# A change to a kernel

A Trainium2 kernel in Tile for eight cores. Each change is traced through the code before it is run; then its result is given, and at the end why.

## The inputs

From the reference program:

~~~python
kernel_name = 'mk_macaron_d1_jaxref_r8_a60bdd'
~~~

The reference program's inputs, by name, type and shape, before any split over the cores:

~~~text
L0_attn_x: bfloat16 [1, 2048, 128]
L0_attn_wq: bfloat16 [128, 128]
L0_attn_w_down: bfloat16 [128, 64]
L0_attn_wk_up: bfloat16 [64, 128]
L0_attn_wv_up: bfloat16 [64, 128]
L0_attn_wo: bfloat16 [128, 128]
L0_ffn_in_proj_w: bfloat16 [384, 128]
L0_ffn_in_proj_b: bfloat16 [384]
L0_ffn_out_proj_w: bfloat16 [128, 128]
L0_ffn_out_proj_b: bfloat16 [128]
L0_ffn_ln1_g: bfloat16 [128]
L0_ffn_ln1_b: bfloat16 [128]
L0_ffn_ln2_g: bfloat16 [128]
L0_ffn_ln2_b: bfloat16 [128]
L0_ffn_wg: bfloat16 [128, 8]
L0_ffn_w1: bfloat16 [8, 128, 512]
L0_ffn_b1: bfloat16 [8, 512]
L0_ffn_w2: bfloat16 [8, 512, 128]
L0_ffn_b2: bfloat16 [8, 128]
~~~

## The kernel

This version passes the check below. Parts that the changes do not touch are left out, as marked.

~~~python
import numpy as np
import ml_dtypes
import concourse.bass as bass
from concourse import mybir
from contextlib import ExitStack
BF = mybir.dt.bfloat16
F32 = mybir.dt.float32
U32 = mybir.dt.uint32
ALU = mybir.AluOpType
AF = mybir.ActivationFunctionType
ALL = [list(range(8))]
CORES = ("core_a", "core_b", "hbm")
LIMIT = 64.0
SCALE = float(1.0 / np.sqrt(np.float32(8.0)))
def input_shard_spec():
    return {
        "L0_ffn_w1": (CORES, None, None),
        "L0_ffn_w2": (CORES, None, None),
        "L0_ffn_b1": (CORES, None),
        "L0_ffn_b2": (CORES, None),
    }
def _shared_table():
    p = np.arange(128)
    ident = np.eye(128)
    center = np.eye(128) - 1.0 / 128
    both = []
    for j in (p % 4, p // 2 % 4):
        both.append(((j[:, None] == j[None]) & (p[:, None] < p[None])).astype(float))
        both.append((j[:, None] == np.arange(4)[None]).astype(float))
    perm = np.zeros((128, 128))
    perm[p, p // 8 * 8 + p % 4 * 2 + p // 4 % 2] = 1
    head = (p[:, None] // 8 % 8 == np.arange(8)[None]).astype(float)
    iota = np.tile(np.arange(8.0), (128, 1))
    return np.concatenate([ident, center, both[0], both[2], perm, both[1], both[3], head, iota], 1).astype(np.float32)
def _core_table():
    p = np.arange(128)
    inv = 1.0 / 10000.0 ** (np.arange(0, 8, 2, dtype=np.float32) / 8)
    freq = inv[(p % 8) // 2]
    out = np.zeros((8, 128, 896), np.float32)
    for c in range(8):
        for a in range(2):
            tok = ((4 * a + p % 4) * 256 + 32 * c + p // 4).astype(np.float32)
            ang = (tok[None] * freq[:, None]).astype(np.float32)
            out[c, :, a * 256 : a * 256 + 128] = np.cos(ang)
            out[c, :, a * 256 + 128 : a * 256 + 256] = np.sin(ang)
        out[c, 0, 512:640] = np.where(p // 16 > c, -1e30, 0.0)
        out[c, 64, 512:640] = out[c, 0, 512:640]
        for f, jj in enumerate((p % 4, p // 2 % 4)):
            for r in range(8):
                for j in range(4):
                    out[c, r * 4 + j, 640 + 128 * f : 768 + 128 * f] = (j < jj) | ((j == jj) & (r < c))
    return out
def kernel(tc, ins, outs):
    nc = tc.nc
    I = {k.replace("L0_ffn_", "").replace("L0_attn_", "a_"): v for k, v in ins.items()}
    out = outs[0]
    bf = ml_dtypes.bfloat16
    shared_d = nc.inline_tensor(_shared_table().astype(bf), name="shared_tab")
    core_d = nc.inline_tensor(_core_table().astype(bf), name="core_tab")
    E = mybir.EngineType
    with ExitStack() as es:
        es.enter_context(tc.manual_schedule(engines={E.PE, E.Activation, E.DVE, E.Pool}))
        wp = es.enter_context(tc.sbuf_pool(name="wp", bufs=1))
        sp = es.enter_context(tc.sbuf_pool(name="sp", bufs=2))
        pp = es.enter_context(tc.sbuf_pool(name="pp", bufs=10))
        early = es.enter_context(ExitStack())
        psP = early.enter_context(tc.psum_pool(name="psP", bufs=7))
        psW = early.enter_context(tc.psum_pool(name="psW", bufs=1))
        psS = psA = psM = None
        def W(shape, dt=BF, name=None):
            return wp.tile(shape, dt, name=name)
        def M(dt=F32, wide=True):
            n = 512 if dt == F32 else 1024
            if psS is None:
                return psP.tile([128, n], dt, name="p", tag="p")
            if wide:
                return psS.tile([128, 2 * n], dt, name="S", tag="S")
            return psM.tile([128, n], dt, name="m", tag="m")
        sh0, sh = W([128, 256], BF, "sh0"), W([128, 408], BF, "sh")
        nc.scalar.dma_start(out=sh0[:], in_=shared_d[:, 0:256])
        ident, center, perm = sh0[:, 0:128], sh0[:, 128:256], sh[:, 256:384]
        before = sh[:, 0:128], sh[:, 128:256]
        page = sh[:, 384:388], sh[:, 388:392]
        head, iota = sh[:, 392:400], sh[:, 400:408]
        wv_s, ow_s = W([128, 128], BF, "wv_s"), W([128, 128], BF, "ow_s")
        nc.scalar.dma_start(out=ow_s[:], in_=I["out_proj_w"][:, :])
        nc.scalar.dma_start(out=wv_s[:], in_=I["in_proj_w"][256:384, :])
        nc.scalar.dma_start(out=sh[:], in_=shared_d[:, 256:664])
        w1_s, w2_s = W([128, 512], BF, "w1_s"), W([128, 4, 128], BF, "w2_s")
        nc.scalar.preload_act_table_set("natural_log_exp_and_others")
        pid = nc.sync.partition_id()
        xv = I["a_x"][0].rearrange("(a j r i) d -> r a i j d", a=2, r=8, i=32)
        x_in = []
        for a in range(2):
            t = W([128, 128], BF, f"x{a}")
            nc.sync.dma_start(out=t[:], in_=xv[bass.ds(pid, 1), a])
            x_in.append(t)
            if a == 0:
                nc.sync.dma_start(out=w1_s[:], in_=I["w1"][0])
                nc.sync.dma_start(out=w2_s[:], in_=I["w2"][0].rearrange("(f p) k -> p f k", p=128))
        ct = W([128, 896], BF, "ct")
        nc.sync.dma_start(out=ct[:], in_=core_d[bass.ds(pid, 1)].rearrange("o p f -> (o p) f"))
        maskK, prior = ct[:, 512:640], (ct[:, 640:768], ct[:, 768:896])
        rowsO, rowsG, rowsB = (W([128, 128], BF, "rows" + n) for n in "OGB")
        for t in (rowsO, rowsG, rowsB):
            nc.vector.memset(t[:], 0.0)
        nc.gpsimd.dma_start(out=rowsO[0:1, :], in_=I["in_proj_b"][256:384].unsqueeze(0))
        nc.gpsimd.dma_start(out=rowsO[1:2, :], in_=I["out_proj_b"][:].unsqueeze(0))
        nc.gpsimd.dma_start(out=rowsG[0:1, :], in_=I["ln1_g"][:].unsqueeze(0))
        nc.gpsimd.dma_start(out=rowsG[1:2, :], in_=I["ln1_b"][:].unsqueeze(0))
        nc.gpsimd.dma_start(out=rowsB[0:4, :], in_=I["b1"][0].rearrange("(f p) -> f p", p=128))
        nc.gpsimd.dma_start(out=rowsB[4:5, :], in_=I["b2"][:, :])
        nc.gpsimd.dma_start(out=rowsB[5:6, :], in_=I["ln2_g"][:].unsqueeze(0))
        nc.gpsimd.dma_start(out=rowsB[6:7, :], in_=I["ln2_b"][:].unsqueeze(0))
        eps = W([128, 1], F32, "eps")
        nc.vector.memset(eps[:], 1e-5)
        mhalf = W([128, 1], F32, "mhalf")
        nc.vector.memset(mhalf[:], -0.5)
        warm_s = W([128, 512], BF, "warm_s")
        nc.vector.memset(warm_s[:], 0.0)
        ones = W([128, 128], BF, "ones")
        nc.vector.memset(ones[:], 1.0)
        onesH = W([128, 4, 32], BF, "onesH")
        nc.vector.memset(onesH[:], 0.0)
        for hh in range(4):
            nc.vector.memset(onesH[:, hh, 8 * hh : 8 * hh + 8], 1.0)
        wg_s = W([128, 8], BF, "wg_s")
        nc.sync.dma_start(out=wg_s[:], in_=I["wg"][:, :])
        wq_s, wd_s = W([128, 128], BF, "wq_s"), W([128, 64], BF, "wd_s")
        wkv_s, wo_s = W([64, 2, 128], BF, "wkv_s"), W([128, 128], BF, "wo_s")
        nc.sync.dma_start(out=wd_s[:], in_=I["a_w_down"][:, :])
        nc.sync.dma_start(out=wkv_s[:, 0, :], in_=I["a_wk_up"][:, :])
        nc.sync.dma_start(out=wkv_s[:, 1, :], in_=I["a_wv_up"][:, :])
        nc.sync.dma_start(out=wq_s[:], in_=I["a_wq"][:, :])
        nc.sync.dma_start(out=wo_s[:], in_=I["a_wo"][:, :])
        W12all = W([128, 8, 128], BF, "W12all")
        b12all = W([128, 128], BF, "b12all")
        Call = [[W([128, 8], BF, f"C{f}{a}") for a in range(2)] for f in range(2)]
        Kall = [W([128, 8, 128], BF, f"K{a}") for a in range(2)]
        Vall = [W([128, 8, 128], BF, f"V{a}") for a in range(2)]
        Fall = [W([64, 8, 2, 128], BF, f"F{a}") for a in range(3)]
        nc.gpsimd.memset(b12all[:].bitcast(F32), 0.0)
        for f in range(2):
            for a in range(2):
                nc.vector.memset(Call[f][a][:], 0.0)
        ohT = [[W([128, 128], BF, f"ohT{f}{a}") for a in range(2)] for f in range(2)]
        for f in range(2):
            for a in range(2):
                nc.gpsimd.memset(ohT[f][a][:].bitcast(F32), 0.0)
        Bnd = W([128, 8, 4], BF, "Bnd")
        Call2 = [[None, None], [W([128, 8], BF, f"D{a}") for a in range(2)]]
        Fall2 = [W([64, 8, 2, 128], BF, f"H{a}") for a in range(2)]
        for a in range(2):
            nc.vector.memset(Call2[1][a][:], 0.0)
        shared_outs = [W12all, b12all, *Call[0], *Call[1], *Kall, *Vall, *Fall, Bnd, *Call2[1], *Fall2]
        cc = es.enter_context(
            tc.collective(replica_groups=ALL, shared_outs=[t[:] for t in shared_outs], sems=len(shared_outs))
        )
        sem_of = {id(t): cc.sems[n] for n, t in enumerate(shared_outs)}
        def gather(dst, src, pattern, to=None, **kw):
            s = sem_of[id(dst)]
            inc = 0
            for t, f in zip(to or [dst[:]], src if isinstance(src, list) else [src]):
                inc += cc.remote_dma_broadcast_einops(t, f, remote_sem=s, repeat=pattern, **kw)
            cc.wait_inc(s, inc, acquire=[dst[:]])
# ... lines 166 to 172 left out
        MC = W([128, 264], F32, "MC")
# ... lines 174 to 181 left out
        LT = W([128, 16], F32, "LT")
# ... lines 183 to 186 left out
        def row(rows, n):
            return ident[:, n : n + 1].to_broadcast([128, 128]), rows[:]
        w12, w12r, b12 = W([128, 128], BF, "w12"), W([128, 128], BF, "w12r"), W([1, 128], BF, "b12")
        colb = W([128, 1], BF, "colb")
# ... lines 191 to 194 left out
        def fold():
# ... lines 196 to 200 left out
            G = W([128, 128], F32, "G")
# ... lines 202 to 225 left out
        def logitw():
# ... lines 227 to 233 left out
            wgg = W([128, 8], F32, "wgg")
            nc.vector.tensor_scalar(wgg[:], wg_s[:], g1c, None, op0=ALU.mult)
            yield
            wgc_p = M()
# ... lines 238 to 303 left out
        def moments(src, nm):
            s6 = sp.tile([128, 6], F32, name="s6")
            nc.vector.bn_stats(s6[:], src)
            mv = sp.tile([128, 2], F32, name="mv" + nm)
            nc.vector.bn_aggr(mv[:], s6[:])
            return mv
        def rsqrt(mv, nm, pool):
            r = sp.tile([128, 1], F32, name="r" + nm)
            if pool:
                nc.gpsimd.tensor_tensor(r[:], mv[:, 1:2], eps[:], op=ALU.add)
                nc.gpsimd.tensor_tensor(r[:], r[:], mhalf[:], op=ALU.pow)
            else:
                nc.scalar.activation(r[:], mv[:, 1:2], AF.Ln, bias=eps[:])
                nc.scalar.activation(r[:], r[:], AF.Exp, scale=-0.5)
            return r[:]
        def ffn(f, a, xin, dst, shadow, pool):
            def m(dt=F32):
                return M(dt, wide=not shadow)
            def rstd(mv, nm, bit):
                return rsqrt(mv, nm, pool & bit)
            def copy(o, i):
                if shadow and f:
                    nc.vector.tensor_copy(o, i)
                else:
                    nc.scalar.copy(o, i)
            if f == 0:
                xT_p = m(BF)
                nc.tensor.transpose(xT_p[:, 0:128], xin, ident)
                xT = sp.tile([128, 128], F32, name="xT")
# ... lines 333 to 339 left out
                nc.tensor.matmul(z[:, 0:128], xT[:], M1[:, 0:128], start=True, stop=True)
            else:
                On = xin
                at_p, z = m(), None
                nc.tensor.matmul(at_p[:, 0:128], perm32[:], x1[a][:], start=True, stop=False)
                yield
# ... lines 346 to 357 left out
            u = sp.tile([128, 128], F32, name="u")
            nc.vector.scalar_tensor_tensor(u[:], z[:, 0:128], r0, (biasC if f else biasbc)[:], op0=ALU.mult, op1=ALU.add)
            yield 0
            ul = sp.tile([128, 8], F32, name="ul")
            lgs = sp.tile([128, 8], F32, name="lgs")
            n1b = sp.tile([128, 128], BF, name="n1b")
            n1 = sp.tile([128, 128], F32, name="n1")
            def router_u():
                nc.vector.scalar_tensor_tensor(ul[:], z[:, 128:136], r0, LT[:, 0:8], op0=ALU.mult, op1=ALU.add)
            def router():
                nc.vector.scalar_tensor_tensor(lgs[:], ul[:], r1, LT[:, 8:16], op0=ALU.mult, op1=ALU.add)
# ... lines 369 to 390 left out
            mx = sp.tile([128, 8], F32, name="mx")
            nc.vector.max(mx[:], lgs[:])
            yield 0
            ix = sp.tile([128, 8], U32, name="ix")
            nc.vector.max_index(ix[:], mx[:], lgs[:])
            yield
            yTb = sp.tile([128, 128], BF, name="yTb")
            nc.vector.tensor_copy(yTb[:], nT_p[:, 0:128])
            yield 0
            oh = sp.tile([128, 8], BF, name="oh")
            nc.vector.tensor_tensor(oh[:], iota32[:], ix[:, 0:1].to_broadcast([128, 8]), op=ALU.is_equal)
            nmx = sp.tile([128, 1], F32, name="nmx")
            nc.vector.tensor_scalar(nmx[:], mx[:, 0:1], -1.0, None, op0=ALU.mult)
            if not shadow:
                oh32 = sp.tile([128, 8], F32, name="oh32")
                nc.vector.tensor_tensor(oh32[:], iota32[:], ix[:, 0:1].to_broadcast([128, 8]), op=ALU.is_equal)
            yield
            def experts(h, P):
                nc.tensor.matmul(P, yTb[:], W12all[:, 4 * h : 4 * h + 4, :].rearrange("p e k -> p (e k)"), start=True, stop=True)
            cnt = M(wide=False)
            nc.tensor.matmul(cnt[0:4, 0:8], page[f], oh[:], start=True, stop=True)
            cs = sp.tile([4, 8], BF, name="cs")
# ... lines 413 to 418 left out
            if not shadow:
                P = []
                for h in range(2):
                    P.append(m()[:, 0:512])
                    experts(h, P[h])
                    yield 0
                P = [t.rearrange("p (e k) -> p e k", e=4) for t in P]
            pm = [sp.tile([128, 4, 128], BF, name=f"pm{h}") for h in range(2)]
            def chosen(h, P):
                nc.vector.tensor_tensor(
                    pm[h][:], P, oh[:, 4 * h : 4 * h + 4].unsqueeze(2).to_broadcast([128, 4, 128]), op=ALU.mult
                )
# ... lines 431 to 436 left out
            ex = sp.tile([128, 8], F32, name="ex")
            es_ = sp.tile([128, 1], F32, name="es_")
# ... lines 439 to 442 left out
            y1 = sp.tile([128, 128], F32, name="y1")
            nc.gpsimd.tensor_tensor(y1[:], n1[:], g1b, op=ALU.mult)
            nc.gpsimd.tensor_tensor(y1[:], y1[:], b1b, op=ALU.add)
            xb = sp.tile([128, 128], F32, name="xb")
            nc.gpsimd.tensor_tensor(xb[:], xin, b2h, op=ALU.add)
            gate = sp.tile([128, 1], F32, name="gate")
            nc.vector.reciprocal(gate[:], es_[:])
            og = sp.tile([128, 8], F32, name="og")
            nc.vector.tensor_tensor(og[:], oh[:], gate[:].to_broadcast([128, 8]), op=ALU.mult)
            yield
            if shadow:
                for h in range(2):
                    P = m()
# ... lines 456 to 463 left out
            if shadow:
                yield
                osel = sp.tile([128, 128], F32, name="osel")
                nc.vector.tensor_copy(osel[:], osel_p[:, 0:128])
                osel = osel[:]
            else:
                osel = osel_p[:, 0:128]
            yield
# ... lines 472 to 477 left out
            kj = sp.tile([128, 8], F32, name="kj")
            gk = sp.tile([128, 1], F32, name="gk")
            nc.vector.scalar_tensor_tensor(kj[:], loc[:, 0:8], 256.0, og[:], op0=ALU.is_lt, op1=ALU.mult, accum_out=gk[:])
            yield 0
            u2 = sp.tile([128, 128], F32, name="u2")
# ... lines 483 to 489 left out
            t = sp.tile([128, 128], F32, name="t")
# ... lines 491 to 494 left out
        def closing(a, On, dst, Call, unlag=lambda n, to=None: None):
            f = 1
            new = lambda shape, nm, dt=F32: sp.tile(shape, dt, name=nm)
# ... lines 498 to 500 left out
            pre = psM.tile([128, 4, 128], F32, name="m", tag="m")
# ... lines 502 to 506 left out
            raw = psA.tile([128, 4, 128], F32, name="acc", tag="acc")
# ... lines 508 to 511 left out
            def rs(var, nm, scale=1.0):
                r = new([128, 1], nm)
                nc.scalar.activation(r[:], var, AF.Ln, bias=eps[:], scale=scale)
                nc.scalar.activation(r[:], r[:], AF.Exp, scale=-0.5)
                return r[:]
            junk, ss = new([128, 128], "junk"), new([128, 2], "ss")
            nc.scalar.activation(junk[:], at[:, 0:128], AF.Square, accum_out=ss[:, 0:1])
            r0 = rs(ss[:, 0:1], "r0", 1 / 128)
            nc.scalar.copy(x2[a][:], raw)
            u, sq, ul = new([128, 128], "u"), new([128, 128], "sq"), new([128, 8], "ul")
            nc.vector.scalar_tensor_tensor(u[:], z[:, 0:128], r0, biasC[:], op0=ALU.mult, op1=ALU.add)
            nc.vector.scalar_tensor_tensor(ul[:], z[:, 128:136], r0, LT[:, 0:8], op0=ALU.mult, op1=ALU.add)
            nc.vector.scalar_tensor_tensor(sq[:], u[:], 1 / 128, u[:], op0=ALU.mult, op1=ALU.mult, accum_out=ss[:, 1:2])
            uT_p = M()
            nc.tensor.transpose(uT_p[:, 0:128], u[:], ident32[:])
            unlag(1, pre)
            r1, s1 = new([128, 1], "r1"), new([128, 1], "s1")
            nc.scalar.activation(s1[:], ss[:, 1:2], AF.Ln, bias=eps[:])
            nc.scalar.activation(r1[:], s1[:], AF.Exp, scale=-0.5)
            nc.scalar.activation(s1[:], s1[:], AF.Exp, scale=0.5)
            r1, s1 = r1[:], s1[:]
            ug, y1, xb = new([128, 128], "ug"), new([128, 128], "y1"), new([128, 128], "xb")
            nc.gpsimd.tensor_tensor(ug[:], u[:], g1b, op=ALU.mult)
            nc.gpsimd.tensor_tensor(y1[:], ug[:], r1.to_broadcast([128, 128]), op=ALU.mult)
            nc.gpsimd.tensor_tensor(y1[:], y1[:], b1b, op=ALU.add)
            nc.gpsimd.tensor_tensor(xb[:], x2[a][:], b2h, op=ALU.add)
            uTb = new([128, 128], "uTb", BF)
            nc.vector.tensor_copy(uTb[:], uT_p[:, 0:128])
            P = []
            for h in range(2):
                P.append(M()[:, 0:512])
                nc.tensor.matmul(
                    P[h], uTb[:], W12all[:, 4 * h : 4 * h + 4, :].rearrange("p e k -> p (e k)"), start=True, stop=True
                )
            P = [t.rearrange("p (e k) -> p e k", e=4) for t in P]
            lgs, mx, ix, nmx = new([128, 8], "lgs"), new([128, 8], "mx"), new([128, 8], "ix", U32), new([128, 1], "nmx")
            oh, oh32, ohs = new([128, 8], "oh", BF), new([128, 8], "oh32"), new([128, 8], "ohs", BF)
            nc.vector.scalar_tensor_tensor(lgs[:], ul[:], r1, LT[:, 8:16], op0=ALU.mult, op1=ALU.add)
            nc.vector.max(mx[:], lgs[:])
            nc.vector.max_index(ix[:], mx[:], lgs[:])
            nc.vector.tensor_scalar(nmx[:], mx[:, 0:1], -1.0, None, op0=ALU.mult)
            nc.vector.tensor_tensor(oh[:], iota32[:], ix[:, 0:1].to_broadcast([128, 8]), op=ALU.is_equal)
            nc.vector.tensor_tensor(oh32[:], iota32[:], ix[:, 0:1].to_broadcast([128, 8]), op=ALU.is_equal)
            nc.vector.tensor_scalar(ohs[:], oh32[:], s1, None, op0=ALU.mult)
            cnt = M(wide=False)
            nc.tensor.matmul(cnt[0:4, 0:8], page[f], oh[:], start=True, stop=True)
            cs = new([4, 8], "cs", BF)
            nc.vector.tensor_copy(cs[:], cnt[0:4, 0:8])
            gather(Call[a], cs[:], "R p f -> S (R p) f", to=[Call[a][0:32]])
            ohT_p = psA.tile([128, 4, 128], F32, name="acc", tag="acc")
            nc.tensor.matmul(ohT_p[0:8, 0, :], ohs[:], ident, start=True, stop=True)
            mvB = moments(y1[:], "B")
            pm0, pm1, pm2 = new([128, 4, 128], "pm0", BF), new([128, 128], "pm1", BF), new([128, 3, 128], "pm2", BF)
            for e in range(3):
                nc.scalar.mul(pm2[:, e, :], P[1][:, 1 + e, :], oh32[:, 5 + e : 6 + e])
                if e == 1:
                    nc.scalar.copy(ohT[f][a][0:8, :], ohT_p[0:8, 0, :])
            nc.vector.tensor_tensor(pm0[:], P[0], oh[:, 0:4].unsqueeze(2).to_broadcast([128, 4, 128]), op=ALU.mult)
            nc.vector.tensor_scalar(pm1[:], P[1][:, 0, :], oh32[:, 4:5], None, op0=ALU.mult)
            osel = M()[:, 0:128]
            nc.tensor.matmul(osel, ident, pm0[:, 0, :], start=True, stop=False)
            nc.tensor.matmul(osel, ohT[f][a][:], b12all[:], start=False, stop=False)
            for t in (pm0[:, 1, :], pm0[:, 2, :], pm0[:, 3, :], pm2[:, 0, :], pm2[:, 1, :], pm2[:, 2, :]):
                nc.tensor.matmul(osel, ident, t, start=False, stop=False)
            nc.tensor.matmul(osel, ident, pm1[:], start=False, stop=True)
            ex, es_, gate = new([128, 8], "ex"), new([128, 1], "es_"), new([128, 1], "gate")
            nc.scalar.activation(ex[:], lgs[:], AF.Exp, bias=nmx[:], accum_out=es_[:])
            rB = rs(mvB[:, 1:2], "rB")
            t, d = [new([128, 128], f"t{n}") for n in "AB"], [new([128, 128], f"d{n}") for n in "AB"]
            nc.vector.scalar_tensor_tensor(t[1][:], y1[:], mvB[:, 0:1], g2h, op0=ALU.subtract, op1=ALU.mult)
            nc.vector.tensor_tensor(es_[:], s1, es_[:], op=ALU.mult)
            nc.vector.reciprocal(gate[:], es_[:])
            loc = M(wide=False)
            nc.tensor.matmul(loc[:, 0:8], before[f], oh[:], start=True, stop=False)
            if a == 1:
                nc.tensor.matmul(loc[:, 0:8], ones[:], Call[0][:], start=False, stop=False)
            nc.tensor.matmul(loc[:, 0:8], prior[f], Call[a][:], start=False, stop=True)
            uA = new([128, 128], "uA")
            nc.vector.scalar_tensor_tensor(uA[:], osel, gate[:], y1[:], op0=ALU.mult, op1=ALU.add)
            mvA = moments(uA[:], "A")
            rA = rs(mvA[:, 1:2], "rA")
            nc.vector.tensor_scalar(t[1][:], t[1][:], rB, None, op0=ALU.mult)
            nc.vector.scalar_tensor_tensor(t[0][:], uA[:], mvA[:, 0:1], g2h, op0=ALU.subtract, op1=ALU.mult)
            nc.gpsimd.tensor_tensor(d[1][:], t[1][:], xb[:], op=ALU.add)
            kj, keep = new([128, 8], "kj"), new([128, 1], "keep")
            nc.vector.scalar_tensor_tensor(kj[:], loc[:, 0:8], 256.0, oh[:], op0=ALU.is_lt, op1=ALU.mult, accum_out=keep[:])
            nc.vector.scalar_tensor_tensor(d[0][:], t[0][:], rA, t[1][:], op0=ALU.mult, op1=ALU.subtract)
            nc.vector.scalar_tensor_tensor(dst, d[0][:], keep[:], d[1][:], op0=ALU.mult, op1=ALU.add)
            yield
        x1 = [W([128, 128], F32, f"x1{a}") for a in range(2)]
        x2 = [W([128, 128], F32, f"x2{a}") for a in range(2)]
        x1T = [W([128, 128], F32, f"x1T{a}") for a in range(2)]
        wo32, woMC = W([128, 128], F32, "wo32"), W([128, 264], F32, "woMC")
        biasC = W([128, 128], F32, "biasC")
        M1c, woC, woM1 = MC[:, 128:264], woMC[:, 0:128], woMC[:, 128:264]
        y3 = [W([128, 128], BF, f"y3{a}") for a in range(2)]
        kxs = [W([128, 128], BF, f"kx{a}") for a in range(2)]
        qxs = [W([128, 4, 32], BF, f"qx{a}") for a in range(2)]
        def qkv(a):
            xT_p = M()
            nc.tensor.transpose(xT_p[:, 0:128], x1[a][:], ident32[:])
            yield 0
            mv3 = moments(x1[a][:], "3")
            yield 0
            xnT = sp.tile([128, 128], BF, name="xnT")
            nc.vector.tensor_copy(xnT[:], xT_p[:, 0:128])
            yield
            r3 = rsqrt(mv3, "3", False)
            yield
            k_p, q_p = M(), M()
            for w in range(4):
                nc.tensor.matmul((k_p, q_p)[w // 2][:, w % 2 * 128 : w % 2 * 128 + 128], wqk[:, w, :], xnT[:], start=True, stop=True)
            v_p = M()
            nc.tensor.matmul(v_p[:, 0:128], xnT[:], wvv[:], start=True, stop=True)
            yield
            r3_p = M()
            nc.tensor.matmul(r3_p[:, 0:128], r3.to_broadcast([128, 128]), ident32[:], start=True, stop=True)
            r3row = r3_p[:, 0:128]
            yield
            cs_ = ct[:, a * 256 : a * 256 + 256]
            abk, ksum = sp.tile([128, 256], F32, name="abk"), sp.tile([128, 128], F32, name="ksum")
            nc.vector.tensor_tensor(abk[:], k_p[:, 0:256], cs_, op=ALU.mult)
            nc.vector.tensor_tensor(ksum[:], abk[:, 0:128], abk[:, 128:256], op=ALU.add)
            yield 0
            kx = kxs[a]
            nc.vector.tensor_tensor(kx[:], r3row, ksum[:], op=ALU.mult)
            gather(Kall[a], kx[:], "R p t -> S p R t")
            yield 0
            abq, qsum = sp.tile([128, 256], F32, name="abq"), sp.tile([128, 128], F32, name="qsum")
            nc.vector.tensor_tensor(abq[:], q_p[:, 0:256], cs_, op=ALU.mult)
            nc.vector.tensor_tensor(qsum[:], abq[:, 0:128], abq[:, 128:256], op=ALU.add)
            qx = qxs[a]
            perm = lambda ap: ap.rearrange("p (i j) -> p j i", j=4)
            nc.vector.tensor_tensor(qx[:], perm(r3row), perm(qsum[:]), op=ALU.mult)
            yield
            v = sp.tile([128, 128], BF, name="v")
            nc.scalar.mul(v[:], v_p[:, 0:128], r3)
            gather(Vall[a], v[:], "R (i jh) f -> S (R i) jh f", sizes={"jh": 8, "i": 16})
            for gl in range(2):
                yield 0
                if gl and a == 0:
                    for hh in range(4):
                        nc.scalar.mul(Qf[a][:, 1, hh, :], qx[:].rearrange("p j i -> p (j i)"), head32[:, 4 + hh : 5 + hh])
                    continue
                nc.vector.tensor_tensor(
                    Qf[a][:, gl, :, :],
                    qx[:].rearrange("p j i -> p (j i)").unsqueeze(1).to_broadcast([128, 4, 128]),
                    head[:, 4 * gl : 4 * gl + 4].unsqueeze(2).to_broadcast([128, 4, 128]),
                    op=ALU.mult,
                )
            yield
            flat = Vp[a][:].rearrange("p x g h c -> p (x g) (h c)")
            vsrc = Vall[a][:].rearrange("p x (g c) -> p (x g) c", g=4)
            for hh in range(4):
                nc.vector.tensor_copy(flat[:, :, 40 * hh : 40 * hh + 8], vsrc[:, :, 8 * hh : 8 * hh + 8])
            yield
        def plan(a):
            blocks = [(b, j, h) for b in range(a + 1) for j in range(4) for h in range(2)]
            units, two = [], []
            for blk in blocks:
                b, j, h = blk
                nj = 4 - j if b == a else 4
                if nj >= 3:
                    units.append(([(blk, 0), (blk, 2)], nj * 128, 1, []))
                    units.append(([(blk, 1), (blk, 3)], nj * 128, 1, [blk]))
                    if len(units) == 4:
                        units[1], units[2] = units[2], units[1]
                elif nj == 2:
                    units.append(([(blk, g) for g in (0, 1, 2, 3)], 256, 2, [blk]))
                else:
                    two.append(blk)
                    if len(two) == 2:
                        units.append(([(bk, g) for g in range(4) for bk in two], 128, 4, list(two)))
            return blocks, units
        def attend(tiles, fill, ended, negmax=None):
            work = []
            for a in tiles:
                blocks, units = plan(a)
                work += [(a, n, blocks, u) for n, u in enumerate(units)]
            where, accs = {}, {}
            def qk(a, n, unit):
                pieces, cols, per, _ = unit
                S = psS.tile([128, 2, 512], F32, name="S", tag="S")
                half = len(pieces) // 2
                for step in range(2):
                    for q0 in range(half):
                        for q in (q0, q0 + half):
                            blk, g = pieces[q]
                            b, j, h = blk
                            diag = b == a
                            if step and not diag:
                                continue
                            rows = slice(0, 64) if g < 2 else slice(64, 128)
                            dst = S[:, q // per, (q % per) * cols : (q % per) * cols + cols]
                            if step == 0:
                                nc.tensor.matmul(
                                    dst,
                                    Kall[b][rows].rearrange("p r (i x) -> p (r i) x", x=8)[:, :, 4 * h + j],
                                    Qf[a][rows, g % 2, :, 32 * (j if diag else 0) : 128],
                                    start=q % per == 0,
                                    stop=not diag and not negmax,
                                    skip_group_check=True,
                                )
                                for jq in range(j if diag else 0, 4) if negmax else ():
                                    c0 = 32 * (jq - (j if diag else 0))
                                    nc.tensor.matmul(
                                        dst.rearrange("p (h c) -> p h c", h=4)[:, :, c0 : c0 + 32],
                                        ident32[0:16, 4 * jq + g : 4 * jq + g + 1].to_broadcast([16, 128]),
                                        negmax[a][0:16, :].rearrange("p (h c) -> p h c", h=4),
                                        start=False,
                                        stop=not diag and jq == 3,
                                        skip_group_check=True,
                                    )
                            else:
                                nc.tensor.matmul(
                                    dst.rearrange("p (h c) -> p h c", h=4)[:, :, 0:32],
# ... lines 728 to 733 left out
                P = pp.tile([128, 2, 512], BF, name="P")
# ... lines 735 to 737 left out
            def pv(a, blk, blocks):
                b, j, h = blk
                first = a not in accs
                if first:
                    accs[a] = psA.tile([128, 4, 128], F32, name="acc", tag="acc")
                j0 = j if b == a else 0
                for which in (1, 0):
                    for hh in range(4):
                        for g in range(4):
                            src = where[(a, blk, g)].rearrange("p (h c) -> p h c", h=4)[:, hh, :]
                            lhsT = Vp[b][:, 4 * h + j, g, hh, :] if which == 0 else onesH[:, hh, :]
                            nc.tensor.matmul(
                                accs[a][32 * g : 32 * g + 32, which, 32 * j0 : 128],
# ... lines 751 to 768 left out
        def normalized(a, acc):
            On = sp.tile([128, 128], F32, name="On")
            R = sp.tile([128, 128], F32, name="R")
            if a == 0:
                nc.vector.reciprocal(R[:], acc[:, 1, :])
            else:
                nc.scalar.activation(R[:], acc[:, 1, :], AF.Ln)
                nc.scalar.activation(R[:], R[:], AF.Exp, scale=-1.0)
            nc.vector.tensor_tensor(
                On[:].rearrange("p (i j two) -> p j i two", j=4, two=2),
                acc[:, 0, :].rearrange("p (j i two) -> p j i two", j=4, two=2),
                R[:].rearrange("p (j i two) -> p j i two", j=4, two=2),
                op=ALU.mult,
            )
            return On[:]
        def later():
            woT_p = M(BF, False)
            nc.tensor.transpose(woT_p[:, 0:128], wo_s[:], ident)
            woT = W([128, 128], F32, "woT")
            nc.vector.tensor_copy(woT[:], woT_p[:, 0:128])
            nc.gpsimd.tensor_copy(wo32[:], wo_s[:])
            yield
            for a in range(2):
                t = M(wide=False)
                nc.tensor.matmul(t[:, 0:128], x1[a][:], perm32[:], start=True, stop=True)
                nc.vector.tensor_copy(x1T[a][:], t[:, 0:128])
                yield
            c_p = M(wide=False)
            nc.tensor.matmul(c_p[:, 0:128], M1T[:], center32, start=True, stop=True)
            nc.tensor.matmul(c_p[:, 128:256], bc[:].to_broadcast([128, 128]), center32, start=True, stop=True)
            nc.vector.tensor_copy(MC[:, 128:256], c_p[:, 0:128])
            nc.vector.tensor_copy(MC[:, 256:264], M1[:, 128:136])
            nc.vector.tensor_copy(biasC[:], c_p[:, 128:256])
            yield
            w_p = M(wide=False)
            nc.tensor.matmul(w_p[:, 0:264], woT[:], MC[:], start=True, stop=True)
            nc.vector.tensor_copy(woMC[:], w_p[:, 0:264])
            yield
        def bounds():
            bnd = W([128, 4], BF, "bnd")
            heads = W([128, 16], F32, "heads")
            nc.vector.memset(heads[:], 0.0)
            for n in range(2):
                nc.vector.tensor_copy(heads[64 * n : 64 * n + 64, 8 * n : 8 * n + 8], head32[64 * n : 64 * n + 64])
            for n, t in enumerate((qxs[0][:].rearrange("p j i -> p (j i)"), kxs[0][:], qxs[1][:].rearrange("p j i -> p (j i)"), kxs[1][:])):
                nc.vector.tensor_reduce(bnd[:, n : n + 1], t, op=ALU.max, apply_absolute_value=True, axis=mybir.AxisListType.X)
            gather(Bnd, bnd[:], "R p c -> S p R c")
            yield
            top = W([128, 4], F32, "top")
            nc.vector.tensor_reduce(top[:], Bnd[:].rearrange("p r c -> p c r"), op=ALU.max, axis=mybir.AxisListType.X)
            both = W([128, 2], F32, "both")
            nc.vector.tensor_tensor(both[:], top[:, 0:2], top[:, 2:4], op=ALU.max)
            prod = W([128, 1], F32, "prod")
            nc.vector.tensor_tensor(prod[:], both[:, 0:1], both[:, 1:2], op=ALU.mult)
            yield
            b_p = M(wide=False)
            nc.tensor.matmul(b_p[0:1, 0:16], prod[:], heads[:], start=True, stop=True)
            yield
            worst = W([1, 1], F32, "worst")
            nc.vector.tensor_reduce(worst[:], b_p[0:1, 0:16], op=ALU.max, axis=mybir.AxisListType.X)
            nc.vector.tensor_scalar(unsafe[:], worst[:], LIMIT / SCALE, None, op0=ALU.is_gt)
            yield
        def rowmax(a):
            top = sp.tile([128, 2, 16], F32, name="rowtop")
            for j in range(4):
                for g in range(4):
                    rows = slice(0, 64) if g < 2 else slice(64, 128)
                    qc = sp.tile([128, 4, 32], BF, name="qc")
                    nc.vector.tensor_copy(qc[rows], Qf[a][rows, g % 2, :, 32 * j : 32 * j + 32])
                    q = qc[rows].rearrange("p h i -> p (h i)")
                    for b in range(a + 1):
                        S = M()
                        if b < a:
                            for h in range(2):
                                nc.tensor.matmul(
                                    S[:, 512 * h : 512 * h + 512], q, Kall[b][rows, 4 * h : 4 * h + 4, :], start=True, stop=True
                                )
                            n = 1024
                        else:
                            n = 256 * (j + 1)
                            for jj in range(j + 1):
                                for h in range(2):
                                    c = 256 * jj + 128 * h
                                    keys = Kall[b][rows].rearrange("p r (i x) -> p (r i) x", x=8)[:, :, 4 * h + jj]
                                    nc.tensor.matmul(S[:, c : c + 128], q, keys, start=True, stop=jj < j)
                                    if jj == j:
                                        nc.tensor.matmul(S[:, c : c + 128], ones[rows], maskK[rows], start=False, stop=True)
                        nc.vector.tensor_reduce(top[:, b, 4 * j + g : 4 * j + g + 1], S[:, 0:n], op=ALU.max, axis=mybir.AxisListType.X)
            if a:
                nc.vector.tensor_tensor(top[:, 0, :], top[:, 0, :], top[:, 1, :], op=ALU.max)
            neg = sp.tile([128, 16], F32, name="neg")
            nc.vector.tensor_scalar(neg[:], top[:, 0, :], -1.0, None, op0=ALU.mult)
            n_p = M(wide=False)
            nc.tensor.transpose(n_p[0:16, 0:128], neg[:], ident32[:])
            negT = sp.tile([16, 128], F32, name=f"negT{a}")
            nc.vector.tensor_copy(negT[:], n_p[0:16, 0:128])
            return negT
        unsafe = W([1, 1], mybir.dt.int32, "unsafe")
        def finish(a):
            ov = out[0].rearrange("(a j r i two) d -> a i j r (two d)", a=2, r=8, i=16, two=2)[a]
            if a == 0:
                gather(Fall[0], y3[0][:], "R (ij two) f -> S ij R two f", sizes={"two": 2})
                nc.sync.dma_start(out=ov, in_=Fall[0][:].rearrange("p r two d -> p r (two d)"))
                return
            for h, eng in ((0, nc.sync), (1, nc.scalar)):
                F = Fall[1 + h]
                gather(F, y3[1][64 * h : 64 * h + 64], "R (ij two) f -> S ij R two f", to=[F[32 * h : 32 * h + 32]], sizes={"two": 2})
            for h, eng in ((0, nc.sync), (1, nc.scalar)):
                F = Fall[1 + h]
                eng.dma_start(out=ov[8 * h : 8 * h + 8], in_=F[32 * h : 32 * h + 32].rearrange("p r two d -> p r (two d)"))
        def run(gen):
            for _ in gen:
                pass
        def chain(*gens):
            for g in gens:
                yield from g
        def zipped(g0, g1, lead):
            n = 0
            for _ in g0:
                n += 1
                if n > lead:
                    next(g1, None)
        scratch = []
        def warm(n, cols=512, to=None):
            if not (scratch or to):
                scratch.append((psA or psW).tile([128, 4, 128], F32, name="acc", tag="acc"))
            for _ in range(n):
                nc.tensor.matmul(
                    (to or scratch[0])[:].rearrange("p a b -> p (a b)")[:, 0:cols], ones[:], warm_s[:, 0:cols], start=True, stop=True
                )
        first = chain(ffn(0, 0, x_in[0][:], x1[0][:], False, 0), qkv(0))
        second = chain(ffn(0, 1, x_in[1][:], x1[1][:], False, 0), qkv(1))
        steps = {"a": first, "b": second, "f": fold(), "l": logitw(), "e": expert(), "r": biases(), "k": kweights()}
        def go(order):
            for ch in order:
                if ch.isdigit():
                    warm(int(ch))
                elif ch != " ":
                    next(steps[ch])
        go(
            "5faafafafbefbbalabfbelbablababaaararkbraraakbabbbabarababbabaabbbaababaaaababka2aaaababbaaaababaabb5bb"
            "bbbbbbbbbabb3"
        )
        assert all(next(g, None) is None for g in steps.values())
        scratch.clear()
        early.close()
        psA, psM, psS = (
            es.enter_context(tc.psum_pool(name=n, bufs=b, reuse_waits="tile")) for n, b in (("psA", 1), ("psM", 1), ("psS", 3))
        )
        beside = chain(later(), bounds())
        On = {}
        tail = closing(1, lambda: On[1], y3[1][:], Call[1], lambda n, to: warm(n, to=to))
        def ended(a, acc):
            nonlocal beside
            if a == 1:
                next(tail)
            On[a] = normalized(a, acc)
            if a == 0:
                beside = chain(beside, iter((None,)), ffn(1, 0, lambda: On[0], y3[0][:], True, 3))
        def coarse(g):
            while next(g, None) == 0:
                pass
        attend((0, 1), lambda m: m > 3 and coarse(beside), ended)
        run(beside)
        finish(0)
        run(tail)
        finish(1)
        flag = nc.values_load(unsafe[:], min_val=0, max_val=1)
        with tc.If(flag > 0):
            neg = [rowmax(a) for a in range(2)]
            again = {}
            def ended2(a, acc):
                again[a] = normalized(a, acc)
            attend((0, 1), lambda m: None, ended2, neg)
            for a in range(2):
                run(closing(a, lambda: again[a], y3[a][:], Call2[1]))
                gather(Fall2[a], y3[a][:], "R (ij two) f -> S ij R two f", sizes={"two": 2})
                ov = out[0].rearrange("(a j r i two) d -> a i j r (two d)", a=2, r=8, i=16, two=2)[a]
                nc.sync.dma_start(out=ov, in_=Fall2[a][:].rearrange("p r two d -> p r (two d)"))
~~~

## The check

Each version is built for the chip and then run in the instruction-level simulator with its race detector on. The run must end, and the outputs must be finite and agree with the reference within bounds. A version can fail by a data race, a semaphore race, a deadlock, NaN or inf, wrong values, a read of memory that it has not written, or a refusal by the build. The simulator fills memory that was never written with NaN and refuses most reads of bytes that still belong to an earlier tile. Tile gives a tile its slot at its first write; tiles of one tag take their slots in the order in which the code first writes them, while other ready work may be reordered; a deadlock over slots is found when the kernel is built.

## Change 1, to the kernel above

~~~diff
--- before.py
+++ after.py
@@ -63,10 +63,10 @@
         wp = es.enter_context(tc.sbuf_pool(name="wp", bufs=1))
         sp = es.enter_context(tc.sbuf_pool(name="sp", bufs=2))
         pp = es.enter_context(tc.sbuf_pool(name="pp", bufs=10))
+        psA, psM = (es.enter_context(tc.psum_pool(name=n, bufs=1)) for n in ("psA", "psM"))
         early = es.enter_context(ExitStack())
-        psP = early.enter_context(tc.psum_pool(name="psP", bufs=7))
-        psW = early.enter_context(tc.psum_pool(name="psW", bufs=1))
-        psS = psA = psM = None
+        psP = early.enter_context(tc.psum_pool(name="psP", bufs=6))
+        psS = None
         def W(shape, dt=BF, name=None):
             return wp.tile(shape, dt, name=name)
         def M(dt=F32, wide=True):
@@ -618,13 +618,15 @@
             yield
             r3 = rsqrt(mv3, "3", False)
             yield
-            k_p, q_p = M(), M()
+            if a:
+                late = psM.tile([128, 512], F32, name="m", tag="m"), psA.tile([128, 4, 128], F32, name="acc", tag="acc")
+                k_p, q_p, v_p, r3_p = late[0][:, 0:256], late[0][:, 256:512], late[1][:, 0, :], late[1][:, 1, :]
+            else:
+                k_p, q_p, v_p, r3_p = M(), M(), M(), M()
             for w in range(4):
                 nc.tensor.matmul((k_p, q_p)[w // 2][:, w % 2 * 128 : w % 2 * 128 + 128], wqk[:, w, :], xnT[:], start=True, stop=True)
-            v_p = M()
             nc.tensor.matmul(v_p[:, 0:128], xnT[:], wvv[:], start=True, stop=True)
             yield
-            r3_p = M()
             nc.tensor.matmul(r3_p[:, 0:128], r3.to_broadcast([128, 128]), ident32[:], start=True, stop=True)
             r3row = r3_p[:, 0:128]
             yield
@@ -891,7 +893,7 @@
         scratch = []
         def warm(n, cols=512, to=None):
             if not (scratch or to):
-                scratch.append((psA or psW).tile([128, 4, 128], F32, name="acc", tag="acc"))
+                scratch.append(psA.tile([128, 4, 128], F32, name="acc", tag="acc"))
             for _ in range(n):
                 nc.tensor.matmul(
                     (to or scratch[0])[:].rearrange("p a b -> p (a b)")[:, 0:cols], ones[:], warm_s[:, 0:cols], start=True, stop=True
@@ -906,15 +908,13 @@
                 elif ch != " ":
                     next(steps[ch])
         go(
-            "5faafafafbefbbalabfbelbablababaaararkbraraakbabbbabarababbabaabbbaababaaaababka2aaaababbaaaababaabb5bb"
-            "bbbbbbbbbabb3"
+            "5f1aafaf1afbffbbalaebrblaeblbrakabaabaakraaab1abrbkr1aabbbbaba1babaabbbaababaaabaa2ba3abaaba1abaaaabab"
+            "abab5bbbab1bbbbbbbbb3"
         )
         assert all(next(g, None) is None for g in steps.values())
         scratch.clear()
         early.close()
-        psA, psM, psS = (
-            es.enter_context(tc.psum_pool(name=n, bufs=b, reuse_waits="tile")) for n, b in (("psA", 1), ("psM", 1), ("psS", 3))
-        )
+        psS = es.enter_context(tc.psum_pool(name="psS", bufs=3, reuse_waits="tile"))
         beside = chain(later(), bounds())
         On = {}
         tail = closing(1, lambda: On[1], y3[1][:], Call[1], lambda n, to: warm(n, to=to))
~~~

### Trace

1. Hunks in order.
 - Hunk 1 opens psA (bufs=1) and psM (bufs=1) before `early`, cuts psP from 7 to 6, and drops psW. `psS = None` stays.
 - Hunk 2 gives `qkv(1)` two tiles: one tag "m" of psM for k_p and q_p, one tag "acc" of psA for v_p and r3_p. `qkv(0)` still takes four M() tiles.
 - Hunk 3 makes `warm` take its scratch tile from psA, tag "acc".
 - Hunk 4 rewrites the `go` string.
 - Hunk 4 also opens only psS (3 buffers) after `early.close()`.

2. PSUM space. Each psP, psA or psM tile is 512 fp32 columns, 2 KiB, one bank. Early phase: 6 + 1 + 1 = 8 banks. Late phase: psS tiles are `[128, 2 * n]`, two banks each, so 3 x 2 + 1 + 1 = 8 banks. The Trainium skill gives 8 banks per partition, so both phases fit exactly. psS takes the six banks that psP gives back.

3. Which pool does M() use? It tests `if psS is None` and returns a psP tile in the whole early phase, `cnt` and `loc` with `wide=False` included. psM therefore has no early user except `late[0]`, and psA has two: the scratch tile of `warm` and `late[1]`. The closures see the later assignment of psS, because it is a local of `kernel`.

4. Shapes and operands of the late tiles. `late[0][:, 0:256]` and `[:, 256:512]` are indexed at 0:128 and 128:256, inside 256. `late[1][:, 0, :]` is [128, 128] and is read at `[:, 0:128]`; `late[1][:, 1, :]` likewise. Each matmul is at most 128 columns in one bank. DVE and ACT read them, both allowed on PSUM.

5. Could start=True on a shared bank spoil a neighbour? The four k/q matmuls each carry start=True and stop=True in one bank, as do v and r3 in the other. The Trainium skill says that `first_mm` clears bits and not data, and none of these products is accumulated later. Values survive, so packing is not a numeric fault.

6. Does the new string still drive each generator the right number of times? Old b's: 35 through the first literal, then 9 and 2, giving 46. New b's: 31 in the first literal, then 15 in the second (2, 3, 1 and 9), giving 46. The a's: 46 and 46. f: 6 and 6. e: 2 and 2. l: 3 and 3. r: 5 and 5. k: 3 and 3. No StopIteration arises from the counts. Whether the new mutual order suits fold, expert, biases, kweights and logitw depends on left-out lines.

7. Lifetime of the scratch tile. `scratch` is filled only when empty:
 `scratch.append(psA.tile([128, 4, 128], F32, name="acc", tag="acc"))`
 The first character "5" creates it and writes it five times, so it takes psA's only slot. Every later digit reuses `scratch[0]`: the 1s, the 2, the 3 in mid-string, the second "5", the "1", and the closing "3". `scratch.clear()` stands after `go`. So the last access to this tile is the closing `warm(3)`.

8. When is `late[1]` first written? The yields of `qkv` in order: transpose 1, moments 2, xnT 3, r3 4, k/q/v matmuls 5, r3_p 6, abk/ksum 7, kx 8, qx 9, v and then gl=0 10, gl=1 11, after the loop 12, end 13. There are 13. If the 46th b stops at yield 13, the v_p matmul runs in the resume that ends at yield 5, which is b number 38.
 The assertion after `go` does one more `next`, and a bare `yield` also returns None, so one yield may still be left. Then the resume is b number 39. More than one left would leave the generator unfinished, and the passing string also has 46 b's.

9. Where are b 38 and b 39 in the string? The second literal is `abab5bbbab1bbbbbbbbb3`. Its b's: 32 and 33 before the 5, 34 to 36 after it, 37 before the "1", then 38 to 46, then "3". So the v_p matmul is issued after "1" and before `warm(3)`, whichever of the two alignments holds.

10. What does that ask of the slot? psA has one buffer and both tiles carry tag "acc".
 - `nc.tensor.matmul(v_p[:, 0:128], xnT[:], wvv[:], ...)` is the first write of `late[1]`, so it needs the slot.
 - The slot returns when the release of scratch is ready, and a release depends on all accessors of the tile.
 - The last three accessors are the warm matmuls of the closing "3".
 - These also run on the tensor engine, after the v_p matmul in the written order.

11. Can the scheduler move the warm matmuls in front? `tc.manual_schedule(engines={E.PE, ...})` names E.PE, so this engine keeps its written order. The v_p matmul would wait for a release that needs matmuls behind it on the same queue. Does the Trainium skill offer a way round? It says that MATMULs start and complete in program order, and the reorder window only pulls LDWEIGHTS ahead, so hardware does not break the cycle.

12. Was this present before? In the old code the scratch tile came from psW, tag "acc", with no other user in the early phase, and psA was a pool opened after `early.close()`. `v_p` and `r3_p` came from psP. The closing "3" was then harmless. Hunks 2 and 3 together create the conflict; the single psA slot is not relieved by `scratch.clear()`, which only empties a Python list.

13. Remaining places. `late[0]` is alone in psM until `later()`, whose tile follows the DVE reads of k_p and q_p. The `acc` tile of `attend` would follow `late[1]`'s readers, the kx and qx multiplies and `nc.scalar.mul(v[:], v_p...)`, all earlier in their queues. In `qkv(0)` the earlier `M()` calls for v_p and r3_p take slots only at their first writes, so moving the calls up costs none. These close.

14. Weighing. Step 10's cycle holds on every schedule: scratch holds the one psA bank, and its last three writes stand behind the write that needs that bank. It would be found while the kernel is built, before any value or race could matter. The forecast is a slot deadlock, with the left-out lines only a small source of doubt.

Verdict before the run: it deadlocks (chance of passing: 6 in 100).

### Result

The version deadlocked.

~~~text
concourse.bass_interp.DeadlockException: Deadlock detected!
Tile acc_640 (needed by I-645, InstMatmult from kernel.py::628) is waiting for a slot of tag 'acc' (without tag= or offset=, a tile's tag is its name) of pool 'psA' (bufs=1); all of that tag's slots are held by acc_255.
If the tiles on a line above must be live at the same time, raise bufs= for their tag or give some of them another tag.
Core 0, ins I-646, InstMatmult from kernel.py::630 deadlocked waiting for instruction I-645, InstMatmult from kernel.py::628 to start in instruction I-646
Core 0, ins I-651, InstTensorTensor from kernel.py::639 deadlocked waiting for instruction I-645, InstMatmult from kernel.py::628 to complete in instruction I-651
Core 0, ins I-651, InstTensorTensor from kernel.py::639 deadlocked waiting for instruction I-646, InstMatmult from kernel.py::630 to complete in instruction I-651
Core 0, ins I-652, InstRemoteDMABroadcastHostgenTriggerAnt from kernel.py::164 deadlocked waiting for instruction I-651, InstTensorTensor from kernel.py::639 to complete in instruction I-652
Core 0, ins I-653, InstRemoteWaitInc from kernel.py::165 deadlocked waiting for instruction I-652, InstRemoteDMABroadcastHostgenTriggerAnt from kernel.py::164 to complete in instruction I-653
Core 0, ins I-656, InstTensorTensor from kernel.py::643 deadlocked waiting for instruction I-651, InstTensorTensor from kernel.py::639 to start in instruction I-656
Core 0, ins I-657, InstTensorTensor from kernel.py::644 deadlocked waiting for instruction I-656, InstTensorTensor from kernel.py::643 to complete in instruction I-657
Core 0, ins I-658, InstTensorTensor from kernel.py::647 deadlocked waiting for instruction I-645, InstMatmult from kernel.py::628 to complete in instruction I-658
Core 0, ins I-658, InstTensorTensor from kernel.py::647 deadlocked waiting for instruction I-657, InstTensorTensor from kernel.py::644 to complete in instruction I-658
Core 0, ins I-658, InstTensorTensor from concourse/kern
~~~

## Trying a fix

Steps 7 to 11 found it: `acc_255` is the scratch tile, `acc_640` is `late[1]`, and I-645 at line 628 is its first v_p write. The closing `warm(3)` needs a tile of its own, so scratch must be dropped before that digit.

~~~diff
--- before.py
+++ after.py
@@ -910,6 +910,8 @@
         go(
             "5f1aafaf1afbffbbalaebrblaeblbrakabaabaakraaab1abrbkr1aabbbbaba1babaabbbaababaaabaa2ba3abaaba1abaaaabab"
-            "abab5bbbab1bbbbbbbbb3"
+            "abab5bbbab1bbbbbbbbb"
         )
+        scratch.clear()
+        go("3")
         assert all(next(g, None) is None for g in steps.values())
         scratch.clear()
~~~

The old scratch tile now ends at the "1" before the v_p write, so psA's slot can pass to `late[1]`. The closing three matmuls take a third acc tile and wait only for the kx, qx and v readers, which need no later tensor work. The bank total stays 8. What remains is the risk of a second fault behind the deadlock, such as the default slot reuse of psA and psM in the late phase. Chance of passing: 86 in 100.

The patched version passed the check.

The run confirms that the cycle is gone and that nothing behind it fails the check; the patched version was not run on a chip. The patch cures the fault and keeps the change. It gives up the overlap of the closing warm matmuls with the kx, qx and v reads, for which they now wait. "needs a tile of its own" and "must be dropped" are too strong: leaving out that digit would also break the cycle.

## Why change 1 failed

The rule that decides the case: a tile's slot is freed by a release that depends on all its accessors, and on an engine held to written order none of them may stand behind the write that waits for the slot. It comes from Tile's slot allocation together with `manual_schedule`, which lists `E.PE`. Before the change scratch came from psW and v_p from psP, so the two never shared a slot.

On a chip. The build stops while the instructions are being ordered, so no program exists and nothing reaches a chip.

The trace in hindsight. The trace named the real cause, and steps 7 to 11 decided it. The counts of the two strings hold on a recount. Step 2's "512 fp32 columns" is loose: `M(BF)` gives 1024 bf16 columns, the same 2 KiB, so its bank count stands. Step 8 left the exact alignment open because parts of `ffn` are left out, but either value gives the same cycle. Step 11's reading of `manual_schedule` rested on its name, and the first result bears it out. Step 13's remark on the `attend` tile rests partly on left-out lines; the patched version passed with one more "acc" tile in front of it.

To carry over. When two tiles come to share a one-slot tag, find the last access of the tile that is written first, including reuses through a kept Python handle. On an engine held to written order, check that it comes before the other tile's first write.
